# A change to a kernel

A Trainium2 kernel in raw Bass. Each change is traced through the code before it is run; then its result is given, and at the end why.

## The inputs

From the reference program:

~~~python
kernel_name = 'mk_xattn_ffn_d1_seqx_r4_7d4b97'
~~~

The reference program's inputs, by name, type and shape:

~~~text
x: float32 [4, 1024, 256]
ctx_1024: float32 [4, 77, 256]
mask_BxS2_bk0: bool [4, 77]
L0_xattn_Wq: float32 [256, 256]
L0_xattn_bq: float32 [256]
L0_xattn_Wk: float32 [256, 256]
L0_xattn_bk: float32 [256]
L0_xattn_Wv: float32 [256, 256]
L0_xattn_bv: float32 [256]
L0_xattn_Wo: float32 [256, 256]
L0_xattn_bo: float32 [256]
L0_ffn_Wr: float32 [256, 8]
L0_ffn_W1: float32 [8, 256, 1024]
L0_ffn_W2: float32 [8, 1024, 256]
~~~

## The kernel

This version passes the check below. Parts that the changes do not touch are left out, as marked.

~~~python
from contextlib import ExitStack
import numpy as np
import concourse.bass as bass
from concourse import mybir
from concourse.alu_op_type import AluOpType as ALU
F32 = mybir.dt.float32
BF16 = mybir.dt.bfloat16
I32 = mybir.dt.int32
U8 = mybir.dt.uint8
ACT = mybir.ActivationFunctionType
AX = mybir.AxisListType
P = 128
B, S, D = 4, 1024, 256
H = 16
DH = D // H
SK = 77
E, FF = 8, 1024
TOK = B * S
CAP = int(1.25 * TOK / E)
KD = D // P
HH = H // KD
HQ = HH // 2
TPG = 4
GT = TPG * P
NG = TOK // GT
GPB = S // GT
CH = -(-HH * SK // P)
PAD = (CH * P - HH * SK)
FC = FF // P
SC = CAP // P
MIN_TILES = 2
BANK = 512
ROW = D + 4
MEAN, RSTD, GATE, TOKEN = D, D + 1, D + 2, D + 3
EPS = 1e-5
MASKED = -3.0e38
FAR = 65536.0
GPI = 2
def wait(eng, sem, value):
    if isinstance(value, int) and value <= 0:
        return
    eng.wait_ge(sem, value)
class Stage:
    def __init__(self, pair, parity):
        self.pair, self.parity = pair, parity
    def count(self, per, more=0):
        if isinstance(self.pair, int):
            return per * (GPI * self.pair + self.parity) + more
        return self.pair * (GPI * per) + (per * self.parity + more)
    def turns(self, per, more=0):
        return self.pair * per + more
def pipeline(eng, step):
    def at(g):
        return Stage(g // GPI, g % GPI) if 0 <= g < NG else None
    def peeled(g):
        step(at(g + 1), at(g), at(g - 1), at(g - 2))
    for g in range(-1, GPI):
        peeled(g)
    with eng.Fori(1, NG // GPI - 1) as pair:
        for par in range(GPI):
            stages = []
            for lag in (-1, 0, 1, 2):
                q = (par - lag) % GPI
                stages.append(Stage(pair + (par - lag - q) // GPI, q))
            step(*stages)
    for g in range(NG - GPI, NG + 2):
        peeled(g)
def experts(eng, step):
    step(Stage(0, 0), Stage(0, 1))
    step(Stage(0, 1), Stage(1, 0))
    with eng.Fori(1, E // GPI - 1) as pair:
        step(Stage(pair, 0), Stage(pair, 1))
        step(Stage(pair, 1), Stage(pair + 1, 0))
    step(Stage(E // GPI - 1, 0), Stage(E // GPI - 1, 1))
    step(Stage(E // GPI - 1, 1), None)
def windows_of(tiles):
    windows = -(-tiles * P // BANK)
    return tiles * P // windows, windows
def skipped_too(c, tiles):
    return 1 if c < tiles - 1 else SC - tiles + 1
def xattn_moe(nc, x, ctxT, mask, wqT, bq, wkT, bk, wvT, bv, woT, bo, wr, w1, w2, out):
    ctx = ExitStack()
    with ctx:
        def sb(name, shape, dt=F32):
            return ctx.enter_context(nc.sbuf_tensor(name, shape, dt))
        def sem(name):
            return ctx.enter_context(nc.semaphore(name))
        slots_dram = nc.dram_tensor("slot_rows", (E * CAP, ROW), F32, kind="Internal").ap()
        ident = sb("ident", [P, P])
        before = sb("before", [P, P], BF16)
# ... lines 91 to 172 left out
        sc_ps = ctx.enter_context(nc.psum_tensor("sc_ps", [P, 4, 512], F32))
        pt = [ctx.enter_context(nc.psum_tensor(f"pt{i}", [P, 512], F32)) for i in range(2)]
        wk = [ctx.enter_context(nc.psum_tensor(f"wk{i}", [P, 512], F32)) for i in range(2)]
# ... lines 176 to 191 left out
        kT_ready = sem("kT_ready")
        kblk_ready = sem("kblk_ready")
        v_ps = sem("v_ps")
        v_nat_ready = sem("v_nat_ready")
# ... lines 196 to 205 left out
        q_ps = sem("q_ps")
        q_ready = sem("q_ready")
        scores_ready = sem("scores_ready")
        masked = sem("masked")
# ... lines 210 to 218 left out
        attn_ps = sem("attn_ps")
        attnU_ready = sem("attnU_ready")
        attnT_ready = sem("attnT_ready")
        proj_ps = sem("proj_ps")
        x1_ready = sem("x1_ready")
        bn2_done = sem("bn2_done")
        moments2 = sem("moments2")
# ... lines 226 to 259 left out
        V_PARTS = KD * (HH + sum(1 for h in range(HH) if h * SK // P != ((h + 1) * SK - 1) // P))
        ATTN_W_LOADS = 5
        KV_LOADS = 6
        def group(s, j=0, n=TPG):
            if isinstance(s.pair, int):
                t = TPG * (GPI * s.pair + s.parity) + j
                return slice(t, t + n)
            return bass.ds(s.pair * (GPI * TPG) + (TPG * s.parity + j), n)
        def by_tiles(eng, e, body):
            if isinstance(e.pair, int):
                n = GPI * e.pair + e.parity
                cell = tiles_used[0:1, n:n + 1]
            else:
                cell = tiles_used[0:1, bass.ds(e.pair * GPI + e.parity, 1)]
            used = eng.value_load(cell, min_val=MIN_TILES, max_val=SC)
            for tiles in range(MIN_TILES, SC + 1):
                with eng.If(used == tiles):
                    body(tiles)
        block = ctx.enter_context(nc.Block())
        waits_passed = sem("waits_passed")
        def wait_alone(eng, sem, value):
            wait(eng, sem, value)
            if not isinstance(value, int):
                eng.sem_inc(waits_passed, 1)
        @block.sync
        def _(sp):
            def load_x(s):
                wait(sp, x_loaded[s.parity], s.turns(16))
                sp.dma_start(x_sb[:, group(s), :], x_tiles[:, group(s), :]).then_inc(x_loaded[s.parity], 16)
            sp.sem_inc(base_stored, 16)
# ... lines 290 to 313 left out
            sp.dma_start(slots_dram.rearrange("(p s) r -> p s r", p=P),
                         zeros[:, None, :].broadcast_to([P, E * CAP // P, ROW])).then_inc(slots_zeroed, 16)
            def load_weights(e, number):
                sp.dma_start(w1_sb[e.parity], w1[number].rearrange("e (k p) f -> p (e k) f", p=P)).then_inc(w_loaded[e.parity], 16)
                sp.dma_start(w2_sb[e.parity], w2[number].rearrange("e (c p) d -> p (e c) d", p=P)).then_inc(w_loaded[e.parity], 16)
            def step(nxt, cur, prev, old):
                number = GPI * old.pair + old.parity if old and isinstance(old.pair, int) else None
                if number == NG - 3:
                    sp.wait_ge(v_now_ready, B)
                    load_weights(Stage(0, 0), slice(0, 1))
                if number == NG - 2:
                    sp.wait_ge(scores_ready, TOK // P)
                    load_weights(Stage(0, 1), slice(1, 2))
                if number == NG - 1:
                    for par in range(GPI):
                        sp.wait_ge(rows_sent[par], 16 * TOK // P // GPI)
                    for par in range(GPI):
                        load_slots(Stage(0, par))
                if old:
                    wait(sp, base_ready, old.count(1, 2))
                    sp.dma_start(out_tiles[:, group(old), :], base[:, :, :]).then_inc(base_stored, 16)
            def load_slots(e):
                if isinstance(e.pair, int):
                    n = (GPI * e.pair + e.parity) * CAP
                    src = slots_dram[n:n + CAP, :]
                else:
                    src = slots_dram[bass.ds(e.pair * (GPI * CAP) + e.parity * CAP, CAP), :]
                wait(sp, y_ready, e.count(SC, -SC))
                sp.dma_start(srow[e.parity], src.rearrange("(s p) r -> p s r", p=P)).then_inc(srow_loaded[e.parity], 16)
# ... lines 343 to 351 left out
        def _(pool):
# ... lines 353 to 378 left out
            def inverse_std(s, var, moments, y, yy, result, step, steps, mv):
                def then(k, ins):
                    ins.then_inc(step, 1)
                    (wait_alone if k == 4 else wait)(pool, step, s.count(steps, k))
                wait_alone(pool, moments, s.count(1, 1))
                then(1, pool.tensor_scalar(var[:, :], mv[:, :, 1], EPS, None, ALU.add))
                then(2, pool.tensor_tensor(y[:, :], var[:, :], neg_half[:, :], ALU.pow))
                then(3, pool.tensor_tensor(yy[:, :], y[:, :], y[:, :], ALU.mult))
                then(4, pool.tensor_tensor(yy[:, :], yy[:, :], var[:, :], ALU.mult))
                then(5, pool.tensor_scalar(yy[:, :], yy[:, :], -0.5, 1.5, ALU.mult, ALU.add))
                return pool.tensor_tensor(result, y[:, :], yy[:, :], ALU.mult)
            def rstd_first(s):
                wait(pool, xn_ready, s.count(1))
                inverse_std(s, var1, moments1, y1, yy1, rstd1[:, :], rstd1_step, 5, mv1).then_inc(rstd1_ready, 1)
            def spread_rsum(s):
                wait(pool, rsum_ready, s.count(1, 1))
                wait_alone(pool, rsumT_ps, s.count(KD))
                pool.tensor_copy(rsum_wide[:, :, :].rearrange("p t (h d) -> p t h d", h=H),
                                 rsum[:, :, :, None].broadcast_to([P, TPG, H, DH])).then_inc(rsum_wide_ready, 1)
            def add_output_bias(s):
                wait(pool, xn_ready, s.count(1, 1))
                pool.tensor_tensor(x_sb[:, group(s), :], x_sb[:, group(s), :],
                                   bo_sb[:, None, :].broadcast_to([P, TPG, D]), ALU.add).then_inc(xb_ready, 1)
            def second_rstd(s):
                r = rows[s.parity]
                inverse_std(s, var2, moments2, y2, yy2, rstd2[:, :], rstd2_step, 8, mv2).then_inc(rstd2_step, 1)
                wait_alone(pool, rstd2_step, s.count(8, 6))
                pool.tensor_copy(r[:, :, RSTD], rstd2[:, :]).then_inc(rstd2_step, 1)
                pool.tensor_copy(r[:, :, MEAN], mv2[:, :, 0]).then_inc(rstd2_step, 1)
            def base_scales(s):
                r = rows[s.parity]
                wait_alone(pool, base_ready, s.count(1, 1))
                pool.tensor_scalar(drop[:, :], keep[:, :], 1.0, None, ALU.subtract).then_inc(base_step, 1)
                pool.wait_ge(base_step, s.count(2, 1))
                pool.tensor_tensor(drs[:, :], drop[:, :], r[:, :, RSTD], ALU.mult).then_inc(base_step, 1)
                wait_alone(pool, base_step, s.count(2, 2))
                pool.tensor_scalar(scale_b[:, :], drs[:, :], -1.0, 1.0, ALU.mult, ALU.add)
                pool.tensor_tensor(shift_b[:, :], drs[:, :], r[:, :, MEAN], ALU.mult).then_inc(scales_ready, 1)
            def dispatch(s):
                wait_alone(pool, route_ready, s.count(1, 1))
                for j in range(TPG):
                    pool.indirect_dma_start(slots_dram, bass.IndirectOffsetOnAxis(ap=slot[s.parity][:, j:j + 1], axis=0),
                                            rows[s.parity][:, j, :], None, bounds_check=E * CAP - 1,
                                            oob_is_err=False).then_inc(rows_sent[s.parity], 16)
            def step(nxt, cur, prev, old):
                if prev and old is None:
                    pool.wait_ge(slots_zeroed, 16)
                if prev:
                    spread_rsum(prev)
                if nxt:
                    rstd_first(nxt)
                if cur is None and nxt:
                    for b in range(B):
                        for m in range(KD):
                            if b == 0 and m == 0:
                                pool.wait_ge(kT_ready, KD)
                            pool.tensor_tensor(
                                kblk[:, b, m, :, :],
                                kT[:, m, b * SK:(b + 1) * SK][:, None, :].broadcast_to([P, HH, SK]),
                                headmask[:, :][:, :, None].broadcast_to([P, HH, SK]), ALU.mult).then_inc(kblk_ready, 1)
                    pool.memset(vblk_mem[:, :], 0.0).then_inc(vblk_zeroed, 1)
                    pool.wait_ge(w_attn_loaded, 16 * ATTN_W_LOADS)
                if nxt:
                    add_output_bias(nxt)
                if old:
                    dispatch(old)
                    base_scales(old)
                if prev:
                    second_rstd(prev)
                if old:
                    wait(pool, rows_sent[old.parity], old.turns(16 * TPG, 16 * TPG))
                    pool.sem_inc(rows_free, 1)
            pipeline(pool, step)
            pool.wait_ge(base_stored, 16 * (NG + 1))
            def send_rows(e, following):
                for c in range(SC):
                    if c == 0:
                        wait(pool, dest_ready, e.count(1, 1))
                    wait_alone(pool, y_ready, e.count(SC, c + 1))
                    pool.indirect_dma_start(out_rows, bass.IndirectOffsetOnAxis(ap=dest[e.parity][:, c:c + 1], axis=0),
                                            y_sb[e.parity][:, c, :], None, bounds_check=TOK - 1,
                                            oob_is_err=False).then_inc(y_sent[e.parity], 16)
            experts(pool, send_rows)
# ... lines 462 to 464 left out
        def _(act):
# ... lines 466 to 473 left out
            def copy_xnT(s):
                for e in range(KD):
                    wait(act, xnT_ps, s.count(KD, e + 1))
                    act.copy(xnT[:, e, :], wk[e][:, :]).then_inc(xnT_ready, 1)
            def bias_queries(s):
                for m in range(KD):
                    wait(act, q_ps, s.count(KD, m + 1))
                    act.activation(qT[s.parity][:, m, :], wk[m][:, :], ACT.Identity,
                                   bias=bq_sb[:, m:m + 1]).then_inc(q_ready, 1)
            def exponentials(s, j):
                wait(act, shifted, s.count(TPG, j + 1))
                act.activation(probs[j % 2][:, 0:H * SK], probs[j % 2][:, 0:H * SK], ACT.Exp).then_inc(probs_ready, 1)
            def copy_probsT(s, j):
                for r, (c0, n) in enumerate(((0, 4), (4, 4), (8, 2))):
                    wait(act, probsT_ps, s.count(3 * TPG, 3 * j + r + 1))
                    act.copy(probsT[s.parity][:, c0:c0 + n, j * P:(j + 1) * P],
                             pt[r % 2][:, 0:n * P].rearrange("p (c q) -> p c q", c=n)).then_inc(probsT_ready, 1)
            def copy_attn(s, m):
                wait(act, attn_ps, s.count(KD, m + 1))
                wait(act, attnT_ready, s.count(KD, m - 1))
                act.copy(attnU[:, m, :], wk[0][:, :]).then_inc(attnU_ready, 1)
            def place_values(s):
                if isinstance(s.pair, int):
                    src = vblk[:, s.pair, :, :]
                else:
                    src = vblk[:, bass.ds(s.pair, 1), :, :].rearrange("p b c n -> p (b c) n")
                wait(act, v_placed, 16 * V_PARTS)
                wait(act, attn_ps, s.count(KD))
                act.copy(v_now[:, :, :], src).then_inc(v_now_ready, 1)
            def rows_without_expert(s):
                wait(act, scales_ready, s.count(1, 2))
                wait(act, base_stored, s.count(16, 16))
                for j in range(TPG):
                    last = act.activation(base[:, j, :], rows[s.parity][:, j, 0:D], ACT.Identity,
                                          bias=shift_b[:, j:j + 1], scale=scale_b[:, j:j + 1])
                last.then_inc(base_ready, 1)
            def copy_tT(s):
                for k in range(KD):
                    wait(act, tT_ps, s.count(KD, k + 1))
                    act.copy(tT[:, k, :], wk[k][:, :]).then_inc(tT_ready, 1)
            def step(nxt, cur, prev, old):
                if prev:
                    copy_probsT(prev, TPG - 1)
                if old:
                    copy_tT(old)
                if cur:
                    exponentials(cur, 0)
                if prev:
                    copy_attn(prev, 0)
                if old:
                    wait(act, lgT_ps, old.count(1, 1))
                    act.copy(lgT[:, :], wk[1][:, :]).then_inc(lgT_ready, 1)
                if cur:
                    copy_probsT(cur, 0)
                    exponentials(cur, 1)
                if prev:
                    copy_attn(prev, 1)
                if old:
                    wait(act, lsh_ready, old.count(1, 1))
                    act.activation(lexp[:, :, :], lsh[:, :, :], ACT.Exp).then_inc(lexp_ready, 1)
                if cur:
                    copy_probsT(cur, 1)
                    exponentials(cur, 2)
                    copy_probsT(cur, 2)
                if nxt:
                    copy_xnT(nxt)
                if cur and cur.parity == 0:
                    place_values(cur)
                if nxt is None and cur is None and prev is None:
                    rows_without_expert(Stage(NG // GPI - 1, 0))
                if old and (cur or prev is None):
                    rows_without_expert(old)
                if cur:
                    exponentials(cur, 3)
                if nxt:
                    bias_queries(nxt)
            pipeline(act, step)
            def copy_tT_slots(e):
                wait(act, tT_slots_ps, e.count(3, 1))
                act.copy(tT_slots[:, 0, 0:4 * P], pt[0][:, :]).then_inc(tT_slots_ready, 1)
                wait(act, tT_slots_ps, e.count(3, 2))
                act.copy(tT_slots[:, 1, 0:4 * P], pt[1][:, :]).then_inc(tT_slots_ready, 1)
                wait(act, tT_slots_ps, e.count(3, 3))
                act.copy(tT_slots[:, :, 4 * P:5 * P],
                         pt[0][:, 0:KD * P].rearrange("p (k s) -> p k s", k=KD)).then_inc(tT_slots_ready, 1)
            copy_tT_slots(Stage(0, 0))
            act.wait_ge(tiles_ready, 1)
            def rectify_hidden(e, following):
                def rectify(tiles):
                    n, windows = windows_of(tiles)
                    for f in range(0, FC, 3 - windows):
                        part = windows * f
                        wait(act, hidden_ps, e.count(2 * FC, 2 // windows * (part + 1)))
                        act.activation(hidden[:, f, 0:n], sc_ps[:, part % 4, 0:n],
                                       ACT.Relu).then_inc(hidden_ready[0], 3 - windows)
                by_tiles(act, e, rectify)
                if following:
                    copy_tT_slots(following)
            experts(act, rectify_hidden)
        @block.vector
        def _(dve):
            dve.wait_ge(kv_loaded, 16 * KV_LOADS)
            dve.tensor_scalar(mask_add[:, :, :], mask_u8[:, :].rearrange("p (b k) -> p b k", b=B),
                              MASKED, None, ALU.mult).then_inc(mask_ready, 1)
            for m in range(KD):
                dve.wait_ge(kT_ps, m + 1)
                dve.tensor_scalar(kT[:, m, :], wk[m][:, 0:B * SK], bk_sb[:, m:m + 1], float(DH) ** -0.5,
                                  ALU.add, ALU.mult).then_inc(kT_ready, 1)
            for i in range(B // 2):
                dve.wait_ge(v_ps, i + 1)
                dve.tensor_tensor(v_nat[:, 2 * i:2 * i + 2, :], pt[i][0:SK, :].rearrange("p (b n) -> p b n", b=2),
                                  bv_sb[0:SK, None, :].broadcast_to([SK, 2, D]), ALU.add).then_inc(v_nat_ready, 1)
            dve.wait_ge(mask_ready, 1)
            def first_moments(s):
                wait(dve, x_loaded[s.parity], s.turns(16, 16))
                wait(dve, moments1, s.count(1))
                for j in range(TPG):
                    last = dve.bn_stats(bn1[:, j, :], x_sb[:, group(s, j, 1), :].rearrange("p a d -> p (a d)"))
                last.then_inc(bn1_done, 1)
                wait_alone(dve, bn1_done, s.count(1, 1))
                for j in range(TPG):
                    last = dve.bn_aggr(mv1[:, j, :], bn1[:, j, :])
                last.then_inc(moments1, 1)
            def first_norm(s):
                wait(dve, rstd1_ready, s.count(1, 1))
                wait(dve, xnT_ps, s.count(KD))
                for j in range(TPG):
                    last = dve.tensor_scalar(xn[:, j:j + 1, :], x_sb[:, group(s, j, 1), :], mv1[:, j, 0:1], rstd1[:, j:j + 1],
                                             ALU.subtract, ALU.mult)
                last.then_inc(xn_ready, 1)
            def mask_scores(s, j):
                row = probs[j % 2][:, 0:H * SK].rearrange("p (q h k) -> p q h k", q=4, h=HQ)
                if isinstance(s.pair, int):
                    add = mask_add[:, s.pair, :]
                else:
                    add = mask_add[:, bass.ds(s.pair, 1), :].rearrange("p b k -> p (b k)")
                wait(dve, scores_ready, s.count(TPG, j + 1))
                wait(dve, probsT_ps, s.count(3 * TPG, 3 * (j - 1)))
                wait(dve, sums_ready, s.count(TPG, j - 1))
                dve.tensor_tensor(row, scores, add[:, None, None, :].broadcast_to([P, 4, HQ, SK]), ALU.add).then_inc(masked, 1)
            def shift_scores(s, j):
                m = rowmax[:, j % 2, :]
                row = probs[j % 2][:, 0:H * SK].rearrange("p (q h k) -> p q h k", q=4, h=HQ)
                wait(dve, masked, s.count(TPG, j + 1))
                dve.tensor_reduce(m, row, AX.X, ALU.max).then_inc(rowmax_ready, 1)
                wait(dve, rowmax_ready, s.count(TPG, j + 1))
                dve.tensor_tensor(row, row, m.rearrange("p (q h) -> p q h", q=4)[:, :, :, None].broadcast_to([P, 4, HQ, SK]),
                                  ALU.subtract).then_inc(shifted, 1)
            def sum_probs(s, j):
                wait(dve, probs_ready, s.count(TPG, j + 1))
                if j == 0:
                    wait(dve, rsum_ready, s.count(1))
                dve.tensor_reduce(sums[:, j, :], probs[j % 2][:, 0:H * SK].rearrange("p (h k) -> p h k", h=H),
                                  AX.X, ALU.add).then_inc(sums_ready, 1)
            def invert_sums(s):
                wait(dve, sums_ready, s.count(TPG, TPG))
                wait(dve, rsum_wide_ready, s.count(1))
                dve.reciprocal(rsum[:, :, :], sums[:, :, :]).then_inc(rsum_ready, 1)
            def normalise_attn(s, m):
                wait(dve, attnU_ready, s.count(KD, m + 1))
                wait(dve, rsumT_ps, s.count(KD, m + 1))
                wait(dve, proj_ps, s.count(2))
                dve.tensor_tensor(attnT[:, m, :], attnU[:, m, :], pt[1 - m][:, :], ALU.mult).then_inc(attnT_ready, 1)
            def add_residual(s):
                r = rows[s.parity]
                wait(dve, xb_ready, s.count(1, 1))
                wait(dve, rows_free, s.count(1, 1))
                wait(dve, base_ready, s.count(1))
                for h in range(2):
                    wait(dve, proj_ps, s.count(2, h + 1))
                    dve.tensor_tensor(r[:, 2 * h:2 * h + 2, 0:D], wk[h][:, :].rearrange("p (t d) -> p t d", t=2),
                                      x_sb[:, group(s, 2 * h, 2), :], ALU.add).then_inc(x1_ready, 1)
            def second_moments(s):
                r = rows[s.parity]
                wait(dve, x1_ready, s.count(2, 2))
                wait(dve, t_ready, s.count(1))
                for j in range(TPG):
                    last = dve.bn_stats(bn2[:, j, :], r[:, j, 0:D])
                last.then_inc(bn2_done, 1)
                wait_alone(dve, bn2_done, s.count(1, 1))
                for j in range(TPG):
                    last = dve.bn_aggr(mv2[:, j, :], bn2[:, j, :])
                last.then_inc(moments2, 1)
            def second_norm(s):
                r = rows[s.parity]
                wait(dve, rstd2_step, s.count(8, 8))
                wait(dve, tT_ps, s.count(KD))
                for j in range(TPG):
                    last = dve.tensor_scalar(t_sb[:, j, :], r[:, j, 0:D], r[:, j, MEAN:MEAN + 1], r[:, j, RSTD:RSTD + 1],
                                             ALU.subtract, ALU.mult)
                last.then_inc(t_ready, 1)
            def choose(s):
                def then(k, ins):
                    ins.then_inc(choice_step, 1)
                    dve.wait_ge(choice_step, s.count(3, k))
                logits = wk[1][:, :].rearrange("p (t c) -> p t c", t=TPG)[:, :, 0:E]
                wait(dve, logits_ps, s.count(1, 1))
                then(1, dve.tensor_reduce(lmax[:, :], logits, AX.X, ALU.max))
                dve.tensor_tensor(lsh[:, :, :], logits, lmax[:, :, None].broadcast_to([P, TPG, E]),
                                  ALU.subtract).then_inc(lsh_ready, 1)
                dve.wait_ge(lsh_ready, s.count(1, 1))
                then(2, dve.scalar_tensor_tensor(cand[:, :, :], lsh[:, :, :], 0.0, rank[:, :, :], ALU.is_equal, ALU.mult))
                then(3, dve.tensor_reduce(cmax[:, :], cand[:, :, :], AX.X, ALU.max))
                dve.tensor_tensor(onehot[:, :, :], cand[:, :, :], cmax[:, :, None].broadcast_to([P, TPG, E]),
                                  ALU.is_equal).then_inc(onehot_ready, 1)
            def place(s):
                def then(k, ins):
                    ins.then_inc(place_step, 1)
                    dve.wait_ge(place_step, s.count(3, k))
                r = rows[s.parity]
                wait(dve, prefix_ps, s.count(1, 1))
                dve.tensor_tensor(posm[:, :, :], wk[1][:, 0:TPG * E].rearrange("p (t e) -> p t e", t=TPG),
                                  onehot[:, :, :], ALU.mult).then_inc(posm_ready, 1)
                dve.tensor_reduce(group_taken[:, :], onehot[:, :, :].rearrange("p t e -> p e t"), AX.X, ALU.add)
                wait(dve, lexp_ready, s.count(1, 1))
                dve.tensor_reduce(esum[:, :], lexp[:, :, :], AX.X, ALU.add)
                wait(dve, scales_ready, s.count(1, 1))
                then(1, dve.tensor_scalar(first[:, :], cmax[:, :], float(-CAP), float(E * CAP), ALU.mult, ALU.add))
                dve.tensor_tensor(taken[:, :], taken[:, :], group_taken[:, :], ALU.add).then_inc(taken_ready, 1)
                dve.reciprocal(pmax[:, :], esum[:, :])
                then(2, dve.tensor_reduce(pos[:, :], posm[:, :, :], AX.X, ALU.add))
                dve.tensor_scalar(keep[:, :], pos[:, :], float(CAP), None, ALU.is_lt)
                dve.tensor_scalar(past[:, :], pos[:, :], float(CAP), FAR, ALU.is_ge, ALU.mult)
                then(3, dve.tensor_tensor(slotf[:, :], first[:, :], pos[:, :], ALU.add))
                dve.tensor_tensor(slot[s.parity][:, :], slotf[:, :], past[:, :], ALU.add)
                dve.tensor_tensor(r[:, :, GATE], pmax[:, :], keep[:, :], ALU.mult)
                dve.tensor_copy(r[:, :, TOKEN], token_no[:, group(s)]).then_inc(route_ready, 1)
            def step(nxt, cur, prev, old):
                if cur:
                    mask_scores(cur, 0)
                if prev:
                    sum_probs(prev, TPG - 1)
                    invert_sums(prev)
                if cur:
                    shift_scores(cur, 0)
                if nxt:
                    first_moments(nxt)
                if cur:
                    mask_scores(cur, 1)
                    shift_scores(cur, 1)
                    sum_probs(cur, 0)
                if prev:
                    normalise_attn(prev, 0)
                if old:
                    choose(old)
                if prev:
                    normalise_attn(prev, 1)
                if nxt:
                    first_norm(nxt)
                if cur:
                    mask_scores(cur, 2)
                if old:
                    place(old)
                if cur:
                    shift_scores(cur, 2)
                    sum_probs(cur, 1)
                if prev:
                    add_residual(prev)
                if cur:
                    mask_scores(cur, 3)
                    shift_scores(cur, 3)
                if prev:
                    second_moments(prev)
                if cur:
                    sum_probs(cur, 2)
                if prev:
                    second_norm(prev)
            pipeline(dve, step)
            def normalise_slots(e):
                r = srow[e.parity]
                wait(dve, srow_loaded[e.parity], e.turns(16, 16))
                wait(dve, tT_slots_ps, e.count(3))
                for c in range(SC):
                    last = dve.tensor_scalar(t_slots[:, c, :], r[:, c, 0:D], r[:, c, MEAN:MEAN + 1], r[:, c, RSTD:RSTD + 1],
                                             ALU.subtract, ALU.mult)
                last.then_inc(t_slots_ready, 1)
                wait(dve, y_sent[e.parity], e.turns(16 * SC))
                wait(dve, dest_ready, e.count(1))
                dve.tensor_scalar(empty[:, :], r[:, :, TOKEN], 0.0, FAR, ALU.is_equal, ALU.mult).then_inc(empty_ready, 1)
                dve.wait_ge(empty_ready, e.count(1, 1))
                dve.scalar_tensor_tensor(dest[e.parity][:, :], r[:, :, TOKEN], -1.0, empty[:, :],
                                         ALU.add, ALU.add).then_inc(dest_ready, 1)
            dve.wait_ge(totals_ps, 1)
            tiles_before = None
            for i, full in enumerate(range(MIN_TILES, SC)):
                result = tiles_used if full == SC - 1 else tiles_f[i % 2]
                if i == 0:
                    last = dve.tensor_scalar(result[:, :], wk[0][:, 0:E], float(full * P), float(MIN_TILES), ALU.is_gt, ALU.add)
                else:
                    dve.wait_ge(tiles_step, i)
                    last = dve.scalar_tensor_tensor(result[:, :], wk[0][:, 0:E], float(full * P), tiles_before[:, :],
                                                    ALU.is_gt, ALU.add)
                last.then_inc(tiles_ready if full == SC - 1 else tiles_step, 1)
                tiles_before = result
            dve.wait_ge(tiles_ready, 1)
            normalise_slots(Stage(0, 0))
            def expert_step(e, following):
                def rectify_and_weigh(tiles):
                    n, windows = windows_of(tiles)
                    for f in range(2 - windows, FC, 3 - windows):
                        if following and f == FC // 2 + 2 - windows:
                            normalise_slots(following)
                        part = windows * f + windows - 1
                        wait(dve, hidden_ps, e.count(2 * FC, 2 // windows * (part + 1)))
                        dve.tensor_scalar(hidden[:, f, (windows - 1) * n:windows * n], sc_ps[:, part % 4, 0:n],
                                          0.0, None, ALU.max).then_inc(hidden_ready[1], 3 - windows)
                    for c in range(tiles):
                        wait(dve, y_ps, e.count(SC, c + 1))
# ... lines 782 to 787 left out
        def _(pe):
# ... lines 789 to 804 left out
            def transpose_xn(s):
                wait(pe, xn_ready, s.count(1, 1))
                wait(pe, x1_ready, s.count(2, -2))
                wait(pe, q_ready, s.count(KD))
                for k in range(KD):
                    for j in range(TPG):
                        last = pe.transpose(wk[k][:, j * P:(j + 1) * P], xn[:, j, k * P:(k + 1) * P], ident[:, :])
                    last.then_inc(xnT_ps, 1)
            def queries(s):
                wait(pe, xnT_ready, s.count(KD, KD))
                for m in range(KD):
                    for k in range(KD):
                        last = pe.matmul(wk[m][:, :], wq_sb[:, k, m * P:(m + 1) * P], xnT[:, k, :],
                                         start=(k == 0), stop=(k == KD - 1))
                    last.then_inc(q_ps, 1)
            def score(s, j):
                if j == 0:
                    wait(pe, q_ready, s.count(KD, KD))
                if isinstance(s.pair, int):
                    krow = kflat[:, s.pair, :, :]
                else:
                    krow = kflat[:, bass.ds(s.pair, 1), :, :].rearrange("p b m c -> p (b m) c")
                wait(pe, masked, s.count(TPG, j))
                for q in range(4):
                    m, c = q // 2, (q % 2) * HQ * SK
                    last = pe.matmul(sc_ps[:, q, 0:HQ * SK], qT[s.parity][:, m, j * P:(j + 1) * P],
                                     krow[:, m, c:c + HQ * SK], start=True, stop=True)
                last.then_inc(scores_ready, 1)
            def transpose_probs(s, j):
                wait(pe, probs_ready, s.count(TPG, j + 1))
                if j == 1:
                    wait(pe, attnT_ready, s.count(KD))
                for r, (c0, n) in enumerate(((0, 4), (4, 4), (8, 2))):
                    wait(pe, probsT_ready, s.count(3 * TPG, 3 * j + (1 if r == 2 else 0)))
                    for i in range(n):
                        m, c = (c0 + i) // CH, (c0 + i) % CH
                        at = m * HH * SK + c * P
                        last = pe.transpose(pt[r % 2][:, i * P:(i + 1) * P], probs[j % 2][:, at:at + P], ident[:, :])
                    last.then_inc(probsT_ps, 1)
            def transpose_rsum(s, running):
                wait(pe, rsum_wide_ready, s.count(1, 1))
                wait(pe, probsT_ready, s.count(3 * TPG, 3 * TPG + (3 if running else 0)))
                for m in range(KD):
                    for j in range(TPG):
                        last = pe.transpose(pt[1 - m][:, j * P:(j + 1) * P], rsum_wide[:, j, m * P:(m + 1) * P], ident[:, :])
                    last.then_inc(rsumT_ps, 1)
            def weigh_values(s, m):
                if m == 0:
                    wait(pe, probsT_ready, s.count(3 * TPG, 3 * TPG))
                    wait(pe, v_now_ready, s.turns(1, 1))
                    wait(pe, tT_ready, s.count(KD))
                else:
                    wait(pe, attnU_ready, s.count(KD, 1))
                for c in range(CH):
                    last = pe.matmul(wk[0][:, :], v_now[:, m * CH + c, :], probsT[s.parity][:, m * CH + c, :],
                                     start=(c == 0), stop=(c == CH - 1))
                last.then_inc(attn_ps, 1)
            def project(s):
                wait(pe, attnT_ready, s.count(KD, KD))
                for h in range(2):
                    if h == 1:
                        wait(pe, posm_ready, s.count(1))
                    for j in range(2):
                        for m in range(KD):
                            last = pe.matmul(wk[h][:, j * D:(j + 1) * D], attnT[:, m, (2 * h + j) * P:(2 * h + j + 1) * P],
                                             wo_sb[:, m, :], start=(m == 0), stop=(m == KD - 1))
                    last.then_inc(proj_ps, 1)
            def transpose_t(s, ahead):
                wait(pe, t_ready, s.count(1, 1))
                wait(pe, q_ready, s.count(KD, KD + ahead * KD))
                for k in range(KD):
                    for j in range(TPG):
                        last = pe.transpose(wk[k][:, j * P:(j + 1) * P], t_sb[:, j, k * P:(k + 1) * P], ident[:, :])
                    last.then_inc(tT_ps, 1)
            def router_logits(s):
                wait(pe, tT_ready, s.count(KD, KD))
                for k in range(KD):
                    last = pe.matmul(wk[1][:, :], wr_sb[:, k, :], tT[:, k, :], start=(k == 0), stop=(k == KD - 1))
                last.then_inc(lgT_ps, 1)
            def transpose_logits(s):
                wait(pe, lgT_ready, s.count(1, 1))
                for j in range(TPG):
                    last = pe.transpose(wk[1][:, j * P:(j + 1) * P], lgT[:, j * P:(j + 1) * P], ident[:, :])
                last.then_inc(logits_ps, 1)
            def count_before(s):
                wait(pe, onehot_ready, s.count(1, 1))
                wait(pe, taken_ready, s.count(1, 1))
                dst = wk[1][:, 0:TPG * E]
                pe.matmul(dst, before[:, :], onehot[:, :, :], start=True, stop=False)
                for j in range(TPG):
                    pe.matmul(wk[1][:, j * E:(j + 1) * E], ones[:, :], taken[:, :], start=False, stop=False)
                for j in range(1, TPG):
                    for i in range(j):
                        last = pe.matmul(wk[1][:, j * E:(j + 1) * E], ones[:, :], onehot[:, i, :], start=False,
                                         stop=(j == TPG - 1 and i == j - 1))
                last.then_inc(prefix_ps, 1)
            def step(nxt, cur, prev, old):
                if cur and cur.parity == 0:
                    wait(pe, kblk_ready, cur.turns(KD, KD))
                if prev:
                    transpose_probs(prev, TPG - 1)
                if cur:
                    score(cur, 0)
                if old:
                    transpose_t(old, 2 if cur else 1 if prev else 0)
                if prev:
                    weigh_values(prev, 0)
                if old:
                    router_logits(old)
                if cur:
                    score(cur, 1)
                    transpose_probs(cur, 0)
                if old:
                    transpose_logits(old)
                if prev:
                    transpose_rsum(prev, cur is not None)
                    weigh_values(prev, 1)
                if cur:
                    score(cur, 2)
                if old:
                    count_before(old)
                if cur:
                    transpose_probs(cur, 1)
                if prev:
                    project(prev)
                if cur:
                    score(cur, 3)
                    transpose_probs(cur, 2)
                if nxt:
                    transpose_xn(nxt)
                    queries(nxt)
            pipeline(pe, step)
            def transpose_slots(e):
                wait(pe, t_slots_ready, e.count(1, 1))
                wait(pe, tT_slots_ready, e.count(3))
                for k in range(KD):
                    for c in range(4):
                        last = pe.transpose(pt[k][:, c * P:(c + 1) * P], t_slots[:, c, k * P:(k + 1) * P], ident[:, :])
                    last.then_inc(tT_slots_ps, 1)
                wait(pe, tT_slots_ready, e.count(3, 1))
                for k in range(KD):
                    last = pe.transpose(pt[0][:, k * P:(k + 1) * P], t_slots[:, 4, k * P:(k + 1) * P], ident[:, :])
                last.then_inc(tT_slots_ps, 1)
            pe.wait_ge(taken_ready, NG + 1)
            pe.wait_ge(x1_ready, 2 * NG)
            pe.matmul(wk[0][:, 0:E], ones[:, :], taken[:, :], start=True, stop=True).then_inc(totals_ps, 1)
            transpose_slots(Stage(0, 0))
            pe.wait_ge(tiles_ready, 1)
            def expert_step(e, following):
                def products(tiles):
                    n, windows = windows_of(tiles)
                    for f in range(FC):
                        for w in range(windows):
                            part = windows * f + w
                            if part >= 4:
                                wait(pe, hidden_ready[part % 2], e.count(FC, (3 - windows) * ((part - 4) // 2 + 1)))
                            for k in range(KD):
                                last = pe.matmul(sc_ps[:, part % 4, 0:n], w1_sb[e.parity][:, k, f * P:(f + 1) * P],
                                                 tT_slots[:, k, w * n:(w + 1) * n], start=(k == 0), stop=(k == KD - 1))
                            last.then_inc(hidden_ps, 2 // windows)
                    if following:
                        transpose_slots(following)
                    for half in range(2):
                        wait(pe, hidden_ready[half], e.count(FC, FC))
                    for c in range(tiles):
                        wait(pe, y_ready, e.count(SC, c - 1))
                        for f in range(FC):
                            last = pe.matmul(wk[(SC * e.parity + c) % 2][:, 0:D], hidden[:, f, c * P:(c + 1) * P],
                                             w2_sb[e.parity][:, f, :], start=(f == 0), stop=(f == FC - 1))
                        last.then_inc(y_ps, skipped_too(c, tiles))
                wait(pe, w_loaded[e.parity], e.turns(32, 32))
                wait(pe, tT_slots_ready, e.count(3, 3))
                by_tiles(pe, e, products)
            experts(pe, expert_step)
def kernel(x, ctx_1024, mask_BxS2_bk0, L0_xattn_Wq, L0_xattn_bq, L0_xattn_Wk, L0_xattn_bk, L0_xattn_Wv, L0_xattn_bv,
# ... lines 980 to 994 left out
    args = [nc.dram_tensor(name, a.shape, mybir.dt.from_np(a.dtype), kind="ExternalInput").ap() for name, a in arrays.items()]
    args.append(nc.dram_tensor("out_x", (B, S, D), F32, kind="ExternalOutput").ap())
# ... lines 997 to 1000 left out
~~~

## The check

Each version is built for the chip and then run in the instruction-level simulator with its race detector on. The run must end, and the outputs must be finite and agree with the reference within bounds. A version can fail by a data race, a semaphore race, a deadlock, NaN or inf, wrong values, a read of memory that it has not written, or a refusal by the build. The simulator fills memory that was never written with NaN and refuses most reads of bytes that still belong to an earlier tile.

## Change 1, to the kernel above

~~~diff
--- before.py
+++ after.py
@@ -513,13 +513,11 @@
                     act.copy(tT[:, k, :], wk[k][:, :]).then_inc(tT_ready, 1)
             def step(nxt, cur, prev, old):
                 if prev:
-                    copy_probsT(prev, TPG - 1)
+                    copy_attn(prev, 0)
                 if old:
                     copy_tT(old)
                 if cur:
                     exponentials(cur, 0)
-                if prev:
-                    copy_attn(prev, 0)
                 if old:
                     wait(act, lgT_ps, old.count(1, 1))
                     act.copy(lgT[:, :], wk[1][:, :]).then_inc(lgT_ready, 1)
@@ -534,19 +532,20 @@
                 if cur:
                     copy_probsT(cur, 1)
                     exponentials(cur, 2)
+                    if cur.parity == 0:
+                        place_values(cur)
                     copy_probsT(cur, 2)
+                    exponentials(cur, 3)
                 if nxt:
                     copy_xnT(nxt)
-                if cur and cur.parity == 0:
-                    place_values(cur)
+                if cur:
+                    copy_probsT(cur, 3)
+                if nxt:
+                    bias_queries(nxt)
                 if nxt is None and cur is None and prev is None:
                     rows_without_expert(Stage(NG // GPI - 1, 0))
                 if old and (cur or prev is None):
                     rows_without_expert(old)
-                if cur:
-                    exponentials(cur, 3)
-                if nxt:
-                    bias_queries(nxt)
             pipeline(act, step)
             def copy_tT_slots(e):
                 wait(act, tT_slots_ps, e.count(3, 1))
@@ -699,12 +698,11 @@
                 dve.tensor_tensor(r[:, :, GATE], pmax[:, :], keep[:, :], ALU.mult)
                 dve.tensor_copy(r[:, :, TOKEN], token_no[:, group(s)]).then_inc(route_ready, 1)
             def step(nxt, cur, prev, old):
+                if prev:
+                    sum_probs(prev, 3)
+                    invert_sums(prev)
                 if cur:
                     mask_scores(cur, 0)
-                if prev:
-                    sum_probs(prev, TPG - 1)
-                    invert_sums(prev)
-                if cur:
                     shift_scores(cur, 0)
                 if nxt:
                     first_moments(nxt)
@@ -727,12 +725,10 @@
                 if cur:
                     shift_scores(cur, 2)
                     sum_probs(cur, 1)
-                if prev:
-                    add_residual(prev)
-                if cur:
                     mask_scores(cur, 3)
                     shift_scores(cur, 3)
                 if prev:
+                    add_residual(prev)
                     second_moments(prev)
                 if cur:
                     sum_probs(cur, 2)
@@ -848,12 +844,13 @@
                     for j in range(TPG):
                         last = pe.transpose(pt[1 - m][:, j * P:(j + 1) * P], rsum_wide[:, j, m * P:(m + 1) * P], ident[:, :])
                     last.then_inc(rsumT_ps, 1)
-            def weigh_values(s, m):
+            def weigh_values(s, m, ahead):
                 if m == 0:
                     wait(pe, probsT_ready, s.count(3 * TPG, 3 * TPG))
                     wait(pe, v_now_ready, s.turns(1, 1))
+                    wait(pe, q_ready, s.count(KD, 2 * KD if ahead else KD))
+                else:
                     wait(pe, tT_ready, s.count(KD))
-                else:
                     wait(pe, attnU_ready, s.count(KD, 1))
                 for c in range(CH):
                     last = pe.matmul(wk[0][:, :], v_now[:, m * CH + c, :], probsT[s.parity][:, m * CH + c, :],
@@ -869,9 +866,10 @@
                             last = pe.matmul(wk[h][:, j * D:(j + 1) * D], attnT[:, m, (2 * h + j) * P:(2 * h + j + 1) * P],
                                              wo_sb[:, m, :], start=(m == 0), stop=(m == KD - 1))
                     last.then_inc(proj_ps, 1)
-            def transpose_t(s, ahead):
+            def transpose_t(s, following):
                 wait(pe, t_ready, s.count(1, 1))
-                wait(pe, q_ready, s.count(KD, KD + ahead * KD))
+                if following:
+                    wait(pe, attnU_ready, s.count(KD, KD + 1))
                 for k in range(KD):
                     for j in range(TPG):
                         last = pe.transpose(wk[k][:, j * P:(j + 1) * P], t_sb[:, j, k * P:(k + 1) * P], ident[:, :])
@@ -899,39 +897,41 @@
                                          stop=(j == TPG - 1 and i == j - 1))
                 last.then_inc(prefix_ps, 1)
             def step(nxt, cur, prev, old):
-                if cur and cur.parity == 0:
-                    wait(pe, kblk_ready, cur.turns(KD, KD))
-                if prev:
-                    transpose_probs(prev, TPG - 1)
-                if cur:
+                if prev:
+                    weigh_values(prev, 0, cur is not None)
+                if cur:
+                    if cur.parity == 0:
+                        wait(pe, kblk_ready, cur.turns(KD, KD))
                     score(cur, 0)
                 if old:
-                    transpose_t(old, 2 if cur else 1 if prev else 0)
-                if prev:
-                    weigh_values(prev, 0)
+                    transpose_t(old, prev is not None)
+                if cur:
+                    score(cur, 1)
                 if old:
                     router_logits(old)
                 if cur:
-                    score(cur, 1)
                     transpose_probs(cur, 0)
                 if old:
                     transpose_logits(old)
                 if prev:
                     transpose_rsum(prev, cur is not None)
-                    weigh_values(prev, 1)
+                    weigh_values(prev, 1, None)
                 if cur:
                     score(cur, 2)
                 if old:
                     count_before(old)
                 if cur:
                     transpose_probs(cur, 1)
+                    score(cur, 3)
                 if prev:
                     project(prev)
                 if cur:
-                    score(cur, 3)
                     transpose_probs(cur, 2)
                 if nxt:
                     transpose_xn(nxt)
+                if cur:
+                    transpose_probs(cur, 3)
+                if nxt:
                     queries(nxt)
             pipeline(pe, step)
             def transpose_slots(e):
~~~

### Trace

1. The diff, hunk by hunk.
 - ACT step, first hunk: `copy_attn(prev, 0)` moves to the front; `copy_probsT(prev, TPG - 1)` leaves (wk[0], attnU, pt).
 - ACT step, second hunk: `place_values(cur)` goes before `copy_probsT(cur, 2)`. `exponentials(cur, 3)` follows that copy, and `copy_probsT(cur, 3)` lands between `copy_xnT(nxt)` and `bias_queries(nxt)`. `rows_without_expert` goes last.
 - DVE step, first hunk: `sum_probs(prev, 3)` and `invert_sums(prev)` before `mask_scores(cur, 0)`.
 - DVE step, second hunk: merged conditions; the order there is unchanged.
 - `weigh_values`: m == 0 waits on q_ready instead of tT_ready; the tT_ready wait moves to m == 1 (wk[0]).
 - `transpose_t`: the q_ready wait becomes attnU_ready when `following` (wk[0], wk[1]).
 - PE step: `weigh_values(prev, 0, ...)` first, then score 0, `transpose_t(old)`, score 1. Score 3 goes before `project(prev)`; `transpose_probs(cur, 3)` goes between `transpose_xn(nxt)` and `queries(nxt)`.

2. Could ACT's new order lock with PE? For middle step g=4 (nxt 5, cur 4, prev 3, old 2), PE opens with weigh(3,0). It needs probsT_ready 12*3+12 = 48, q_ready 2*3+4 = 10 and v_now_ready 2. ACT gave all of these in step 3: `copy_probsT(cur, 3)`, `bias_queries(nxt)` for group 4, and place_values for pair 1 in step 2. ACT's first item, copy_attn(3,0), needs attn_ps 7, which is that matmul chain. No cycle.

3. Does exp(4,3) depend on something behind it? It needs shifted 20. DVE's mask_scores(4,3) needs scores_ready 20 (score 3, now before `project`), probsT_ps 48+6 = 54 and sums_ready 18. transpose_probs(4,1) gives 54, its r=2 part waiting on probsT_ready 48+4 = 52, the first copy of j=1. ACT makes that copy earlier. `transpose_xn` waits x1_ready 2*5-2 = 8, groups 0..3; add_residual(3) comes after shift 3 and needs only `project(3)` from PE. `project` h=1 waits posm_ready 3, place(2), which needs count_before(2), earlier on PE. The chain moves forward.

4. place_values: is v_now overwritten early? Cur=4 waits attn_ps 8, both chains of groups 0..3; weigh(3,1) precedes score(4,2) on PE. So v_now's readers are finished, and PE reaches that chain without place_values(4).

5. rows_without_expert last: does add_residual need it in the same step? For s=3 it waits base_ready 3. SP's wait for `old.count(1, 2)` after group 7 is 9 with eight calls, so one increment is given beforehand in lines left out. Value 3 then means groups 0 and 1, while old is 2. Group 1 was handled in step 3. Pool's base_scales(2) also wants 3. Both are met before ACT finishes step 4.

6. DVE front: sum_probs(3,3) needs probs_ready 16, given by exp(3,3) in step 3. mask_scores(4,0) writes probs[0] after probsT_ps 45 and sums_ready 15, whose last users of probs[0] were j=2. mask_scores(4,1) waits probsT_ps 48 and sums_ready 16, covering j=3. These buffers close.

7. pt: transpose_probs(4,0) waits probsT_ready 48, every copy of group 3. transpose_rsum(3) waits 48+3 = 51, the copies of (4,0). transpose_probs(4,1) waits attnT_ready 8, the DVE reads of pt for group 3. Closed.

8. wk in middle step 4. In step 3, queries(4) wrote wk[0] and wk[1]; the q_ready 10 wait covers both reads. transpose_t(2) waits attnU_ready 2*2+3 = 7, copy_attn(3,0), so wk[0] is free. weigh(3,1) waits tT_ready 6, both copies of group 2, and attnU_ready 7. The earlier reads by add_residual(2) were closed in step 3 by `wait(pe, x1_ready, s.count(2, -2))` in transpose_xn(4): 6, groups 0..2. That line sits inside `if nxt`.

9. Does the x1_ready protection exist at the end? Step 7 has nxt None, cur 7, prev 6, old 5. PE issues `project(6)`, whose h=0 part writes wk[0], then transpose_probs(7,2) and transpose_probs(7,3), with no transpose_xn. DVE reads wk[0] in add_residual(6):
 `dve.tensor_tensor(r[:, 2 * h:2 * h + 2, 0:D], wk[h][:, :]...` with `.then_inc(x1_ready, 1)`, values 13 and 14.
 Step 8 (cur None, prev 7, old 6) opens on PE with `weigh_values(prev, 0, cur is not None)`, which writes wk[0].

10. Which waits stand before that write? probsT_ready 12*7+12 = 96, v_now_ready 4, q_ready 14+2 = 16. The value 16 came from bias_queries(7) in step 6. The value 96 comes from copy_probsT(7,3), which follows transpose_probs(7,3), which follows exp(7,3) after shifted 32. On DVE, shift_scores(7,3) is issued before add_residual(6), so that chain says nothing of the read. The last ACT copies wait only on probsT_ps. PE's own transpose waits are probs_ready, attnT_ready 14 and probsT_ready; attnT_ready 14 is normalise_attn(6), also before add_residual. project's posm_ready 6 is place(5), earlier too.

11. Did the removed lines close it? Formerly transpose_t(6) preceded weigh(7,0); its t_ready 7 is set by second_norm(6), after add_residual(6) on DVE. In addition m == 0 waited on tT_ready 14. Both now come after the write. The new `wait(pe, tT_ready, s.count(KD))` under m == 1 comes one chain too late for the m == 0 matmul, which starts with start=True on wk[0]. Nothing orders the DVE read of project(6)'s result with it. The Trainium skill's PSUM page states that TensorE writing and VectorE reading one bank and quadrant together is a collision error and needs a semaphore by bank and quadrant.

12. Remaining drain: step 8's transpose_t(6) waits t_ready 7, which covers wk[1]; step 9's transpose_t(7) waits t_ready 8, after add_residual(7). Step 0 has no prev; step 1's weigh(0,0) waits q_ready 4, enough for queries(1). The parts of `expert_step` and `rectify_and_weigh` left out come later and are not touched by the diff.

13. Weighing: no waiting cycle was found, and middle steps are covered by x1_ready in transpose_xn. Step 8 lacks it: the PE write of wk[0] for group 7 is unordered with DVE's add_residual(6) read on every schedule, even when timing keeps them apart. Wrong sums for group 6 would be only a timing-dependent result of the same fault. The forecast is a data race on PSUM bank wk[0].

Verdict before the run: it fails with a data race (chance of passing: 5 in 100).

### Result

The version failed with a data race.

~~~text
PsumBankConflict: PSUM bank conflict (core 0): PE WRITE(wk0) and the earlier DVE READ(wk0) both use PSUM bank 6, partitions 0-31, and nothing orders them: the earlier instruction is DVE instruction #441 and engine PE is only synchronized with DVE instructions through #440.
Prior Instruction I-2778 : DVE TensorTensor wait:S[proj_ps]>=13 out=[dt.float32@rows0_set:[[1040, 128], [260, 2], [1, 256]]] in=[dt.float32@wk0_set:[[512, 128], [1, 512]], dt.float32@x_sb_set+6144:[[8192, 128], [1, 512]]] op=AluOpType.add  update:S[x1_ready]++1
Current Instruction I-5015 :  PE Matmult wait:S[q_ready]>=16 out=[dt.float32@wk0_set:[[512, 128], [1, 512]]] in=[dt.float32@probsT1_set:[[5120, 128], [1, 512]], dt.float32@v_now_set:[[1280, 128], [1, 128]]] start_tensor_calc=True stop_tensor_calc=False tile_size=(128, 128) tile_position=(0, 0) 
~~~

## Trying a fix

Steps 9 to 11 found this: PE I-5015 is `weigh_values` for group 7, and DVE I-2778 is `add_residual(6)` h=0, instruction #441; PE's ordering reaches only #440. The repair must wait for `x1_ready` before `wk[0]` is overwritten, preserving the early chain.

~~~diff
--- before.py
+++ after.py
@@ -850,4 +850,5 @@
                     wait(pe, v_now_ready, s.turns(1, 1))
                     wait(pe, q_ready, s.count(KD, 2 * KD if ahead else KD))
+                    wait(pe, x1_ready, s.count(2))
                 else:
                     wait(pe, tT_ready, s.count(KD))
~~~

For group 7 the wait asks for 14, so both halves of `add_residual(6)` have finished; `project(6)` precedes it on PE, so no cycle arises. Group 0 asks for 0 and skips it, and middle groups repeat a count already met in `transpose_xn`. The later drain writes have their own waits. The remaining risk is a fault in the expert phase or left-out aliases that this race hid. Chance of passing: 86 in 100.

The patched version passed the check.

The pass confirms that the added wait closes the reported race and that the patched version ends without a deadlock in the simulator; it was not run on a chip. The argument against a cycle named only `project(6)`, but `add_residual(6)` also waits for `xb_ready`, `rows_free` and `base_ready`, and the first increments of `rows_free` stand in lines left out, so it is the pass that settles the deadlock. The patch cures the fault and keeps the change's order. For group 7 it orders slightly more than `wk[0]` needs: the 14 also covers h=1, which reads `wk[1]`, while 13 would suffice. Nor was a wait for `x1_ready` the only repair, as "must" has it: by the code, issuing `add_residual(prev)` before `shift_scores(cur, 3)` again would also order this read before the write, through `probsT_ready` 96; that was not run.

## Why change 1 failed

Two engines' accesses to one PSUM bank and quadrant have to be ordered, by the check's rule and by the Trainium skill's PSUM page, which says that accesses at the same time raise a collision error and that a colliding read mostly returns wrong data. Here the two also touch the same columns, so a write that came wholly before the read would hand `add_residual(6)` values of group 7. Whether the timing on a chip lets either happen was not tried. Besides the two covers in step 11, the passing kernel had a third: `add_residual(prev)` was issued before `shift_scores(cur, 3)`, so the chain from `shifted` 32 to `probsT_ready` 96 carried the read to PE.

The trace in hindsight. Steps 9 to 11 decided it, naming the bank and the count that the message prints. Step 1 is false on the second DVE hunk: "the order there is unchanged". `add_residual(prev)` stood before `mask_scores(cur, 3)` and now follows `shift_scores(cur, 3)`. Step 10 uses the new order correctly, but step 11 lists two lost covers where there were three. The message settles that no wait of PE reaches the read. It does not settle the absence of a deadlock; the pass of the patched version does so for that order of work. Step 12 set aside the left-out parts of `expert_step` and `rectify_and_weigh`, and the verdict did not rest on them.

To carry over. When a pipelined step is reordered so that a write comes earlier or a read later, check the first and the drain steps separately for each PSUM bank concerned: a wait inside `if nxt` is gone where `nxt` is None, and a reader moved behind the instruction that others wait on loses its cover too.
